# A change to a kernel

A Trainium2 kernel in raw Bass. Each change is traced through the code before it is run; then its result is given, and at the end why.

## The inputs

From the reference program:

~~~python
kernel_name = 'mk_conv_preact_d2_conv_nchw64_r2_238195'
~~~

The reference program's inputs, by name, type and shape:

~~~text
x: float32 [4, 32, 128, 128]
L0_conv_W_in: float32 [255, 32]
L0_conv_W_dw: float32 [85, 1, 3, 3]
L0_conv_fft_weight: float32 [85, 1, 1, 8, 5]
L0_conv_W_out: float32 [32, 85]
L1_conv_W_in: float32 [255, 32]
L1_conv_W_dw: float32 [85, 1, 3, 3]
L1_conv_fft_weight: float32 [85, 1, 1, 8, 5]
L1_conv_W_out: float32 [32, 85]
~~~

## The kernel

This version passes the check below.

~~~python
from contextlib import ExitStack
import numpy as np
import concourse.bass as bass
import concourse.mybir as mybir
F32 = mybir.dt.float32
F16 = mybir.dt.float16
I32 = mybir.dt.int32
ALU = mybir.AluOpType
ACT = mybir.ActivationFunctionType
AX = mybir.AxisListType
RMAX = bass.bass_isa.ReduceOp.max
LAYERS = 2
B, C, H, W = 4, 32, 128, 128
HID = 85
P = 8
TH, TW = 16, 8
PIX = TH * TW
STRIPS = W // TW
TPS = H // TH
POS = STRIPS * TPS
SC = (H + 2) * TW
SW = H * TW
ROWS = H // STRIPS
GC = B * HID
XS = 16.0
WS = 32.0
BS = 256.0
US = 1 / 128
SS = XS * WS
UNROLL = 2 * TPS
EPS = 1e-5
HI, LO = 0, 1
A, BB, T = range(3)
KINDS = 3
GROUPS = [((HI, 0, HI), (HI, 1, HI)),
          ((HI, 0, LO), (HI, 1, LO)),
          ((LO, 0, HI), (LO, 1, HI)),
          ((HI, -1, HI), (HI, -1, LO))]
PASSES = [(A, -1), (A, 0), (A, 1), (BB, -1), (BB, 0), (BB, 1), (T, -1)]
NPASS = len(PASSES)
ORDER = (0, 1, -1)
PROJECTIONS = 3
TAPS = 11
PLACED = PROJECTIONS + TAPS
PAIRS_HI = [(k, b) for k in (0, 1, 3) for b in range(B)]
PAIRS_LO = [(2, b) for b in range(B)]
THIRDS = [(k, b) for b in range(B) for k in range(3)]
PAIRS = len(PAIRS_HI) + len(PAIRS_LO)
FIRST_LOADS = [(PAIRS_HI[q::3], PAIRS_LO[q::3], THIRDS[q::3]) for q in range(3)]
def build(nc, x_in, w_raw, w_fft, w_out, basis, inverse, eye32, fold, y_out):
    ctx = ExitStack()
    with ctx:
        def sb(name, shape, dt=F32):
            return ctx.enter_context(nc.sbuf_tensor(name, shape, dt))
        def sem(name):
            return ctx.enter_context(nc.semaphore(name))
        x = sb("x", [128, H, W])
        xn = sb("xn", [128, H, TW + 2])
        parts = [sb(f"parts{i}", [128, 2, 3, SC], F16) for i in range(2)]
        stack = [sb(f"stack{i}", [128, KINDS, B, SC], F16) for i in range(2)]
        yo = [sb(f"yo{i}", [128, SW]) for i in range(2)]
        bas = sb("bas", [128, 2, 128], F16)
        inv = sb("inv", [128, 2, 128], F16)
        id32 = sb("id32", [128, 128])
        fold_sb = sb("fold_sb", [P * (P // 2 + 1), 128])
        raw = [sb(f"raw{i}", [128, 12 * HID]) for i in range(LAYERS)]
        win = [r[:, 0:3 * HID] for r in raw]
        wdw = [r[:, 3 * HID:] for r in raw]
        fft = [sb(f"fft{i}", [P * (P // 2 + 1), HID]) for i in range(LAYERS)]
        vh = sb("vh", [128, 9, HID], F16)
        vl = sb("vl", [128, 9, HID], F16)
        wh = sb("wh", [128, 3 * HID], F16)
        wl = sb("wl", [128, 3 * HID], F16)
        amax = sb("amax", [128, 3, LAYERS])
        amaxr = sb("amaxr", [128, 3, LAYERS])
        tops = sb("tops", [128, 2, LAYERS])
        p2 = sb("p2", [128, 2, LAYERS])
        ip2 = sb("ip2", [128, 2, LAYERS])
        cw = [sb(f"cw{i}", [128, NPASS, HID], F16) for i in range(LAYERS)]
        pw = [sb(f"pw{i}", [128, 2, HID], F16) for i in range(LAYERS)]
        weff = [sb(f"weff{i}", [128, HID]) for i in range(LAYERS)]
        wo = [sb(f"wo{i}", [HID, C]) for i in range(LAYERS)]
        gsc = [sb(f"gsc{i}", [128, 1]) for i in range(LAYERS)]
        osc = [sb(f"osc{i}", [128, 1]) for i in range(LAYERS)]
        st = sb("st", [128, 2 * STRIPS, 6])
        mv = sb("mv", [128, 2])
        ve = sb("ve", [128, 1])
        power = sb("power", [128, 1])
        nr = sb("nr", [128, 4])
        rstd = sb("rstd", [128, 1])
        uh = sb("uh", [128, 2, GC], F16)
        ul = sb("ul", [128, 2, GC], F16)
        g = sb("g", [128, 2, GC])
        y32 = sb("y32", [128, 2, GC])
        yh = sb("yh", [128, 2, GC], F16)
        yl = sb("yl", [128, 2, GC], F16)
        f = sb("f", [128, 2, GC])
        ft = sb("ft", [HID, 2, B * 128])
        def bank(name):
            return ctx.enter_context(nc.psum_tensor(name, [128, 512], F32))
        ps_s = [bank("ps_s0"), bank("ps_s1")]
        ps_u = [bank("ps_u0"), bank("ps_u1")]
        ps_g, ps_z, ps_ft, ps_o = (bank(n) for n in ("ps_g", "ps_z", "ps_ft", "ps_o"))
        s_const = sem("s_const")
        s_basis = sem("s_basis")
        s_w = [sem(f"s_w{i}") for i in range(LAYERS)]
        s_wo = sem("s_wo")
        s_x = [sem(f"s_x{i}") for i in range(STRIPS)]
        s_zero = sem("s_zero")
        s_amax = sem("s_amax")
        s_all = sem("s_all")
        s_fold = sem("s_fold")
        s_weff = sem("s_weff")
        s_chain = sem("s_chain")
        s_ready = sem("s_ready")
        s_scaled = sem("s_scaled")
        s_merged = sem("s_merged")
        s_wh = sem("s_wh")
        s_wl = sem("s_wl")
        s_vh = sem("s_vh")
        s_vl = sem("s_vl")
        s_var = sem("s_var")
        s_root = sem("s_root")
        s_power = sem("s_power")
        s_edge = sem("s_edge")
        s_xn = sem("s_xn")
        s_xh = sem("s_xh")
        s_xl = sem("s_xl")
        s_stk = [[sem(f"s_stk_{kind}{i}") for kind in ("pairs", "thirds")] for i in range(2)]
        s_first = [[sem(f"s_first_{kind}_{q}") for kind in ("pairs", "thirds")] for q in ("act", "pool")]
        s_u = sem("s_u")
        s_uh = sem("s_uh")
        s_ul = sem("s_ul")
        s_z = sem("s_z")
        s_y = sem("s_y")
        s_yh = sem("s_yh")
        s_yl = sem("s_yl")
        s_gate = sem("s_gate")
        s_gelu = sem("s_gelu")
        s_s = sem("s_s")
        s_f = sem("s_f")
        s_ftp = sem("s_ftp")
        s_ft = sem("s_ft")
        s_o = sem("s_o")
        s_res = sem("s_res")
        s_out = [sem(f"s_out{i}") for i in range(2)]
        block = ctx.enter_context(nc.Block())
        def need(eng, semaphore, value):
            if not isinstance(value, int) or value > 0:
                eng.wait_ge(semaphore, value)
        LEAD = 3
        FIRST = 4
        ITERS = (POS - LEAD - FIRST) // UNROLL - 1
        TAIL = FIRST + ITERS * UNROLL
        def schedule(eng, step):
            for i in range(-LEAD, FIRST):
                step(i, 0, True)
            with eng.Fori(0, ITERS) as it:
                for i in range(FIRST, FIRST + UNROLL):
                    step(i, it, False)
            for i in range(TAIL, POS + 4):
                step(i, 0, True)
        def live(i, offset, edge):
            return not edge or 0 <= i + offset < POS
        def staged(i, parts_of_a_strip):
            if i < FIRST:
                s, at = 1, 2 * (i + LEAD)
                mine = [p for p in (at, at + 1) if p in parts_of_a_strip.values()]
                if i == FIRST - 1:
                    mine = [p for p in parts_of_a_strip.values() if p >= at]
                return s, mine
            s, at = i // TPS + 1 + (i % TPS >= FIRST), (i - FIRST) % TPS
            return s, [parts_of_a_strip[at]] if at in parts_of_a_strip and s < STRIPS else []
        def load_pair(eng, s, load, loaded):
            k, b = load
            (part, dx, _), (part2, dx2, _) = GROUPS[k]
            src = parts[s % 2][C * b:C * b + C, part, dx + 1:dx2 + 2, :]
            if dx2 == dx:
                src = src.broadcast_to([C, 2, SC])
            eng.dma_start(stack[s % 2][C * k:C * k + C, A:BB + 1, b, :], src).then_inc(loaded, 16)
        def load_third(eng, s, load, loaded):
            k, b = load
            eng.dma_start(stack[s % 2][C * k:C * k + C, T, b, 0:SC - TW * k],
                          parts[s % 2][C * b:C * b + C, LO, 0, TW * k:SC]).then_inc(loaded, 16)
        def load_strip(eng, l, s, loads, loaded):
            hi, lo, thirds = loads
            need(eng, s_s, l * POS + (s - 1) * TPS)
            for k in (0, 1, 3):
                _, (_, dx, _) = GROUPS[k]
                eng.wait_ge(s_xh, 3 * (l * STRIPS + s) + ORDER.index(dx) + 1)
                for load in hi:
                    if load[0] == k:
                        load_pair(eng, s, load, loaded[0])
            eng.wait_ge(s_xl, 3 * (l * STRIPS + s) + ORDER.index(1) + 1)
            for load in lo:
                load_pair(eng, s, load, loaded[0])
            eng.wait_ge(s_xl, 3 * (l * STRIPS + s) + ORDER.index(-1) + 1)
            for load in thirds:
                load_third(eng, s, load, loaded[1])
        def store(sp, s):
            sp.wait_ge(s_res, (LAYERS - 1) * POS + (s + 1) * TPS)
            sp.dma_start(y_out[:, s * SW:(s + 1) * SW], yo[s % 2][:, :]).then_inc(s_out[s % 2], 16)
        @block.sync
        def _(sp):
            def load_weights(l):
                sp.dma_start(raw[l][:, :], w_raw[l]).then_inc(s_w[l], 16)
                sp.dma_start(fft[l][:, :], w_fft[l]).then_inc(s_w[l], 16)
            for s in range(STRIPS):
                if s == 1:
                    load_weights(0)
                    load_weights(1)
                    sp.dma_start(fold_sb[:, :], fold).then_inc(s_basis, 16)
                sp.dma_start(x[:, ROWS * s:ROWS * s + ROWS, :].rearrange("p r w -> p (r w)"),
                             x_in[:, ROWS * W * s:ROWS * W * (s + 1)]).then_inc(s_x[s], 16)
            sp.dma_start(bas[:, :, :], basis).then_inc(s_const, 16)
            sp.dma_start(inv[:, :, :], inverse).then_inc(s_const, 16)
            sp.dma_start(id32[:, :], eye32).then_inc(s_const, 16)
            for l in range(LAYERS):
                sp.dma_start(wo[l][:, :], w_out[l]).then_inc(s_wo, 16)
            for l in range(LAYERS):
                load_strip(sp, l, 0, FIRST_LOADS[0], s_stk[0])
                for s in range(1, STRIPS):
                    load_strip(sp, l, s, (PAIRS_HI, PAIRS_LO, THIRDS), s_stk[s % 2])
                    if l == LAYERS - 1 and s >= 2:
                        store(sp, s - 2)
            for s in (STRIPS - 2, STRIPS - 1):
                store(sp, s)
            for parity in s_out:
                sp.wait_ge(parity, 16 * STRIPS // 2)
        @block.tensor
        def _(pe):
            mm = nc.tensor.matmul
            pe.wait_ge(s_basis, 16)
            for l in range(LAYERS):
                pe.wait_ge(s_w[l], 32)
                mm(ps_u[l][:, 0:HID], fold_sb[:, :], fft[l][:, :], start=True, stop=True).then_inc(s_fold, 1)
            pe.wait_ge(s_const, 48)
            for l in range(LAYERS):
                base = l * POS
                def step(i, it, edge, l=l, base=base):
                    n = base + i + UNROLL * it
                    s = ps_s[i % 2]
                    def pixels(kind, i, b, dy, rows=128):
                        at = TW * (1 + TH * (i % TPS) + dy)
                        return stack[(i // TPS) % 2][0:rows, kind, b, at:at + PIX]
                    def conv(b):
                        for m, (kind, dy) in enumerate(PASSES):
                            rows = 3 * C if kind == T else 128
                            mm(s[:, HID * b:HID * (b + 1)], pixels(kind, i, b, dy, rows), cw[l][0:rows, m, :],
                               start=(b == 0 and m == 0), stop=False)
                    def project(bank, which, i, images):
                        for b in images:
                            t = mm(bank[:, HID * b:HID * (b + 1)], pixels(A, i, b, 0), pw[l][:, which, :],
                                   start=(b == 0), stop=(b == B - 1))
                        return t
                    def stacks_loaded(s, kind):
                        def count(loads):
                            return (len(loads[0] + loads[1]), len(loads[2]))[kind]
                        usual = count((PAIRS_HI, PAIRS_LO, THIRDS))
                        strips = l * (STRIPS // 2) + s // 2 + 1 + it
                        less = 0 if s % 2 else (l + 1) * (usual - count(FIRST_LOADS[0]))
                        pe.wait_ge(s_stk[s % 2][kind], strips * (16 * usual) - 16 * less)
                        if s == 0:
                            for q in (1, 2):
                                pe.wait_ge(s_first[q - 1][kind], (l + 1) * 16 * count(FIRST_LOADS[q]))
                    if live(i, 0, edge):
                        need(pe, s_f, n - 1)
                        if i % TPS == 0:
                            stacks_loaded(i // TPS, 1)
                        if i == 0:
                            pe.wait_ge(s_ready, PLACED * (l + 1))
                            pe.wait_ge(s_wo, 16 * LAYERS)
                        conv(0)
                    if live(i, -2, edge):
                        k = i % 2
                        need(pe, s_f, n - 1)
                        need(pe, s_ft, n - 2)
                        for b in range(B):
                            t = nc.tensor.transpose(ps_ft[0:HID, b * 128:(b + 1) * 128],
                                                    f[:, k, HID * b:HID * (b + 1)], id32[:, :])
                        t.then_inc(s_ftp, 1)
                    if live(i, 0, edge):
                        need(pe, s_gelu, n)
                        project(ps_g, 1, i, range(B // 2))
                        conv(1)
                    if live(i, 3, edge):
                        if (i + 3) % TPS == 0:
                            stacks_loaded((i + 3) // TPS, 0)
                        if i == -3:
                            pe.wait_ge(s_ready, PLACED * l + PROJECTIONS)
                            pe.wait_ge(s_weff, LAYERS)
                        need(pe, s_uh, n + 2)
                        need(pe, s_ul, n + 2)
                        project(ps_u[(i + 3) % 2], 0, i + 3, range(B)).then_inc(s_u, 1)
                    if live(i, 0, edge):
                        project(ps_g, 1, i, range(B // 2, B)).then_inc(s_gate, 1)
                        conv(2)
                    if live(i, 2, edge):
                        k = i % 2
                        need(pe, s_uh, n + 3)
                        need(pe, s_y, n + 2)
                        mm(ps_z[:, 0:GC], bas[:, 0, :], uh[:, k, :], start=True, stop=False)
                        mm(ps_z[:, 0:GC], bas[:, 1, :], uh[:, k, :], start=False, stop=False)
                        need(pe, s_ul, n + 3)
                        mm(ps_z[:, 0:GC], bas[:, 0, :], ul[:, k, :], start=False, stop=True).then_inc(s_z, 1)
                    if live(i, 0, edge):
                        conv(3)
                        k = i % 2
                        need(pe, s_yh, n + 1)
                        mm(s[:, 0:GC], inv[:, 0, :], yh[:, k, :], start=False, stop=False)
                        mm(s[:, 0:GC], inv[:, 1, :], yh[:, k, :], start=False, stop=False)
                        need(pe, s_yl, n + 1)
                        mm(s[:, 0:GC], inv[:, 0, :], yl[:, k, :], start=False, stop=True).then_inc(s_s, 1)
                    if live(i, -3, edge):
                        k = (i - 3) % 2
                        need(pe, s_ft, n - 2)
                        need(pe, s_res, n - 3)
                        for b in range(B):
                            o = mm(ps_o[C * b:C * b + C, 0:128], wo[l][:, :], ft[:, k, b * 128:(b + 1) * 128],
                                   start=True, stop=True)
                        o.then_inc(s_o, 1)
                schedule(pe, step)
        @block.scalar
        def _(act):
            def arrange(l):
                def rows(group):
                    return slice(C * group, C * group + C)
                def hi_of_projection():
                    act.wait_ge(s_scaled, l + 1)
                    need(act, s_ready, PLACED * l)
                    need(act, s_wl, l)
                    nc.scalar.activation(wh[:, :], win[l], ACT.Copy).then_inc(s_wh, 1)
                def hi_of_taps():
                    act.wait_ge(s_merged, l + 1)
                    need(act, s_vl, l)
                    nc.scalar.activation(vh[:, :, :].rearrange("p t o -> p (t o)"), wdw[l], ACT.Copy).then_inc(s_vh, 1)
                def copy(dst, src):
                    nc.scalar.activation(dst, src, ACT.Copy).then_inc(s_ready, 1)
                def taps(k, kind, first):
                    _, dx, part = GROUPS[k][kind]
                    copy(cw[l][rows(k), first:first + 3, :], (vh, vl)[part][rows(k), dx + 1::3, :])
                def projections():
                    act.wait_ge(s_wh, l + 1)
                    act.wait_ge(s_wl, l + 1)
                    for k, w in ((0, wh), (1, wl), (2, wh)):
                        copy(pw[l][rows(k), :, :], w[rows(k), HID:3 * HID].rearrange("p (a o) -> p a o", a=2))
                def pairs(kind):
                    act.wait_ge(s_vh, l + 1)
                    act.wait_ge(s_vl, l + 1)
                    for k in range(4):
                        taps(k, kind, 3 * kind)
                def thirds():
                    act.wait_ge(s_vh, l + 1)
                    for k in range(3):
                        copy(cw[l][rows(k), 6, :], vh[rows(k), 3 * k, :])
                return [hi_of_projection, hi_of_taps, projections, lambda: pairs(A), lambda: pairs(BB), thirds]
            act.wait_ge(s_zero, 4 + LAYERS)
            for piece in arrange(0):
                piece()
            for l in range(LAYERS):
                base = l * POS
                pieces = arrange(1) if l == 0 else []
                def hi_part(s, it, dx, l=l):
                    act.wait_ge(s_xn, l * STRIPS + s + 2 * it + 1)
                    if dx == ORDER[0]:
                        need(act, s_s, l * POS + (s - 2 + 2 * it) * TPS + 1 if l or s > 1 else 0)
                    nc.scalar.activation(
                        parts[s % 2][:, HI, 1 + dx, TW:TW + SW].rearrange("p (r w) -> p r w", w=TW),
                        xn[:, :, 1 + dx:1 + dx + TW], ACT.Copy).then_inc(s_xh, 1)
                for dx in ORDER:
                    hi_part(0, 0, dx)
                load_strip(act, l, 0, FIRST_LOADS[1], s_first[0])
                def step(i, it, edge, l=l, base=base, pieces=pieces):
                    n = base + i + UNROLL * it
                    if live(i, -2, edge):
                        need(act, s_ftp, n - 1)
                        need(act, s_o, n - 3)
                        nc.scalar.activation(ft[:, i % 2, :], ps_ft[0:HID, 0:B * 128], ACT.Copy).then_inc(s_ft, 1)
                    if live(i, 3, edge):
                        k = (i + 3) % 2
                        need(act, s_u, n + 4)
                        need(act, s_z, n + 2)
                        nc.scalar.activation(uh[:, k, :], ps_u[k][:, 0:GC], ACT.Copy, scale=US).then_inc(s_uh, 1)
                    if live(i, 0, edge):
                        need(act, s_gate, n + 1)
                        need(act, s_f, n - 1)
                        nc.scalar.activation(g[:, i % 2, :], ps_g[:, 0:GC], ACT.Gelu,
                                             scale=gsc[l][:, 0:1]).then_inc(s_gelu, 1)
                    if live(i, 2, edge):
                        need(act, s_y, n + 3)
                        need(act, s_s, n + 1)
                        nc.scalar.activation(yh[:, i % 2, :], y32[:, i % 2, :], ACT.Copy).then_inc(s_yh, 1)
                    s, mine = staged(i, {1: 1, 3: 3, 5: 5})
                    for part in mine:
                        hi_part(s, it, ORDER[part // 2])
                    if 0 < i - TAIL <= len(pieces):
                        pieces[i - TAIL - 1]()
                schedule(act, step)
        @block.gpsimd
        def _(pool):
            nc.gpsimd.memset(power[:, :], -0.5).then_inc(s_power, 1)
            pool.wait_ge(s_power, 1)
            pool.wait_ge(s_amax, 1)
            nc.gpsimd.partition_all_reduce(amaxr[:, :, :].rearrange("p a b -> p (a b)"), amax[:, :, :].rearrange("p a b -> p (a b)"),
                                           128, RMAX).then_inc(s_all, 1)
            for l in range(LAYERS):
                base = l * POS
                pool.wait_ge(s_var, l + 1)
                nc.gpsimd.tensor_tensor(nr[:, 0:1], ve[:, :], power[:, :], ALU.pow).then_inc(s_root, 1)
                load_strip(pool, l, 0, FIRST_LOADS[2], s_first[1])
                def step(i, it, edge, base=base):
                    n = base + i + UNROLL * it
                    if live(i, 2, edge):
                        k = i % 2
                        need(pool, s_s, n + 1)
                        need(pool, s_yh, n + 3)
                        nc.gpsimd.tensor_tensor(yl[:, k, :], y32[:, k, :], yh[:, k, :], ALU.subtract).then_inc(s_yl, 1)
                schedule(pool, step)
        @block.vector
        def _(dve):
            links = [0]
            v = nc.vector
            def link(ins):
                links[0] += 1
                ins.then_inc(s_chain, 1)
                dve.wait_ge(s_chain, links[0])
            def maxima():
                for l in range(LAYERS):
                    dve.wait_ge(s_w[l], 32)
                    for k, (rows, w) in enumerate(((128, win[l]), (128, wdw[l]), (P * (P // 2 + 1), fft[l][:, :]))):
                        last = v.tensor_reduce(amax[0:rows, k, l:l + 1], w, AX.X, ALU.max,
                                               apply_absolute_value=True)
                last.then_inc(s_amax, 1)
            def scales():
                dve.wait_ge(s_all, 1)
                v.tensor_scalar(tops[:, 0, :], amaxr[:, 0, :], 1e-30, None, ALU.max)
                link(v.scalar_tensor_tensor(tops[:, 1, :], amaxr[:, 1, :], 1e-30, amaxr[:, 2, :], ALU.max, ALU.max))
                link(v.tensor_scalar(p2[:, :, :].bitcast(I32), tops[:, :, :].bitcast(I32), 0x7F800000, None,
                                     ALU.bitwise_and))
                link(v.reciprocal(ip2[:, :, :], p2[:, :, :]))
                for l in range(LAYERS):
                    v.tensor_scalar(gsc[l][:, :], p2[:, 0, l:l + 1], 1.0 / SS, None, ALU.mult)
                    v.tensor_scalar(osc[l][:, :], p2[:, 0, l:l + 1], p2[:, 1, l:l + 1], 1.0 / SS, ALU.mult, ALU.mult)
            def prepare(l):
                taps = wdw[l].rearrange("p (t o) -> p t o", t=9)
                def scale():
                    v.tensor_scalar(win[l], win[l], ip2[:, 0, l:l + 1], WS, ALU.mult,
                                    ALU.mult).then_inc(s_scaled, 1)
                def merge():
                    dve.wait_ge(s_scaled, l + 1)
                    v.scalar_tensor_tensor(taps, taps, ip2[:, 1, l:l + 1],
                                           win[l][:, None, 0:HID].broadcast_to([128, 9, HID]),
                                           ALU.mult, ALU.mult).then_inc(s_merged, 1)
                def lo_of_projection():
                    dve.wait_ge(s_wh, l + 1)
                    need(dve, s_ready, PLACED * l)
                    v.tensor_tensor(wl[:, :], win[l], wh[:, :], ALU.subtract).then_inc(s_wl, 1)
                def lo_of_taps():
                    dve.wait_ge(s_vh, l + 1)
                    v.tensor_tensor(vl[:, :, :], taps, vh[:, :, :], ALU.subtract).then_inc(s_vl, 1)
                return [scale, merge, lo_of_projection, lo_of_taps]
            def spectra():
                for l in range(LAYERS):
                    dve.wait_ge(s_fold, l + 1)
                    v.tensor_scalar(weff[l][:, :], ps_u[l][:, 0:HID], ip2[:, 1, l:l + 1], 1.0 / (BS * BS * US),
                                    ALU.mult, ALU.mult).then_inc(s_weff, 1)
            link(v.memset(amax[:, :, :], 0.0))
            for i in range(2):
                v.memset(parts[i][:, :, :, 0:TW], 0.0).then_inc(s_zero, 1)
                v.memset(parts[i][:, :, :, SC - TW:SC], 0.0).then_inc(s_zero, 1)
            for l in range(LAYERS):
                v.memset(pw[l][:, :, :], 0.0).then_inc(s_zero, 1)
            early = {1: [maxima], 6: [scales], 7: prepare(0)[:2], 9: [spectra], 10: prepare(0)[2:3],
                     11: prepare(0)[3:]}
            for s in range(STRIPS):
                for piece in early.get(s, []):
                    piece()
                dve.wait_ge(s_x[s], 16)
                for h in range(2):
                    row = ROWS * s + ROWS // 2 * h
                    last = v.bn_stats(st[:, 2 * s + h, :],
                                      x[:, row:row + ROWS // 2, :].rearrange("p r w -> p (r w)"))
            link(last)
            for l in range(LAYERS):
                base = l * POS
                link(v.bn_aggr(mv[:, :], st[:, :, :].rearrange("p a b -> p (a b)")))
                v.tensor_scalar(ve[:, :], mv[:, 1:2], EPS, None, ALU.add).then_inc(s_var, 1)
                dve.wait_ge(s_root, l + 1)
                link(v.tensor_scalar(nr[:, 1:2], nr[:, 0:1], nr[:, 0:1], ve[:, 0:1], ALU.mult, ALU.mult))
                link(v.tensor_scalar(nr[:, 2:3], nr[:, 1:2], -0.5, 1.5, ALU.mult, ALU.add))
                link(v.tensor_scalar(rstd[:, :], nr[:, 2:3], nr[:, 0:1], XS, ALU.mult, ALU.mult))
                def norm(s, it, l=l):
                    if s == 0:
                        need(dve, s_xl, 3 * l * STRIPS)
                        v.memset(xn[:, :, 0], 0.0).then_inc(s_edge, 1)
                        dve.wait_ge(s_edge, 2 * l + 1)
                    need(dve, s_xl, 3 * (l * STRIPS + s + 2 * it))
                    left, right = (1 if s == 0 else 0), TW + (1 if s == STRIPS - 1 else 2)
                    if s == STRIPS - 1:
                        v.memset(xn[:, :, right], 0.0).then_inc(s_edge, 1)
                        dve.wait_ge(s_edge, 2 * l + 2)
                    v.tensor_scalar(xn[:, :, left:right], x[:, :, bass.ds(TW * s + 2 * TW * it + left - 1, right - left)],
                                    mv[:, 0:1], rstd[:, 0:1], ALU.subtract, ALU.mult).then_inc(s_xn, 1)
                def lo_part(s, it, dx, l=l):
                    dve.wait_ge(s_xn, l * STRIPS + s + 2 * it + 1)
                    dve.wait_ge(s_xh, 3 * (l * STRIPS + s + 2 * it) + ORDER.index(dx) + 1)
                    part = parts[s % 2][:, :, 1 + dx, TW:TW + SW].rearrange("p a (r w) -> p a r w", w=TW)
                    v.tensor_tensor(part[:, LO], xn[:, :, 1 + dx:1 + dx + TW], part[:, HI],
                                    ALU.subtract).then_inc(s_xl, 1)
                def strip_stats(s, it=0):
                    for h in range(2):
                        row = H // 2 * h
                        last = v.bn_stats(st[:, bass.ds(2 * s + h + 4 * it, 1), :].rearrange("p a b -> p (a b)"),
                                          x[:, row:row + H // 2, bass.ds(TW * s + 2 * TW * it, TW)])
                    return last
                norm(0, 0)
                for dx in ORDER:
                    lo_part(0, 0, dx)
                pieces = prepare(1) if l == 0 else []
                def step(i, it, edge, l=l, base=base, pieces=pieces):
                    n = base + i + UNROLL * it
                    if live(i, -1, edge):
                        k = (i - 1) % 2
                        need(dve, s_s, n)
                        need(dve, s_gelu, n)
                        need(dve, s_ftp, n - 2)
                        v.tensor_tensor(f[:, k, :], ps_s[k][:, 0:GC], g[:, k, :], ALU.mult).then_inc(s_f, 1)
                    if live(i, -4, edge):
                        q = i - 4
                        need(dve, s_o, n - 3)
                        if l == LAYERS - 1 and q % TPS == 0:
                            need(dve, s_out[(q // TPS) % 2], 16 * (q // TPS // 2 + it))
                        xv = x[:, TH * (q % TPS):TH * (q % TPS) + TH, bass.ds(TW * (q // TPS) + 2 * TW * it, TW)]
                        at = PIX * (q % TPS)
                        yv = xv if l + 1 < LAYERS else yo[(q // TPS) % 2][:, at:at + PIX].rearrange("p (r w) -> p r w", w=TW)
                        v.scalar_tensor_tensor(yv, ps_o[:, 0:128].rearrange("p (r w) -> p r w", w=TW),
                                               osc[l][:, 0:1], xv, ALU.mult, ALU.add).then_inc(s_res, 1)
                        if l + 1 < LAYERS and i % TPS == 3:
                            dve.wait_ge(s_res, n - 3)
                            last = strip_stats(i // TPS - 1, it)
                            if i == POS + 3:
                                link(last)
                    s, mine = staged(i, {0: 0, 2: 2, 4: 4, 6: 6})
                    for part in mine:
                        if part == 0:
                            norm(s, it)
                        else:
                            lo_part(s, it, ORDER[part // 2 - 1])
                    if live(i, 3, edge):
                        k = (i + 3) % 2
                        need(dve, s_uh, n + 4)
                        need(dve, s_z, n + 2)
                        v.scalar_tensor_tensor(ul[:, k, :], ps_u[k][:, 0:GC], US, uh[:, k, :],
                                               ALU.mult, ALU.subtract).then_inc(s_ul, 1)
                    if live(i, 2, edge):
                        k = i % 2
                        need(dve, s_z, n + 3)
                        need(dve, s_yl, n + 1)
                        v.tensor_tensor(y32[:, k, :].rearrange("p (b o) -> p b o", b=B),
                                        ps_z[:, 0:GC].rearrange("p (b o) -> p b o", b=B),
                                        weff[l][:, None, :].broadcast_to([128, B, HID]),
                                        ALU.mult).then_inc(s_y, 1)
                    if 0 <= i - TAIL < len(pieces):
                        pieces[i - TAIL]()
                schedule(dve, step)
def fourier():
    yy, xx = np.meshgrid(np.arange(P), np.arange(P), indexing="ij")
    comps, sources, seen = [], [], set()
    for kh in range(P):
        for kw in range(P // 2 + 1):
            if (kh, kw) in seen:
                continue
            mirror = ((-kh) % P, (-kw) % P)
            seen |= {(kh, kw), mirror}
            theta = 2 * np.pi * (kh * yy + kw * xx) / P
            src = [(kh, kw), mirror] if kw in (0, P // 2) else [(kh, kw)]
            if mirror == (kh, kw):
                comps.append(np.cos(theta) / P)
                sources.append(src[:1])
            else:
                for wave in (np.cos(theta), np.sin(theta)):
                    comps.append(wave * np.sqrt(2) / P)
                    sources.append(src)
    assert len(comps) == P * P
    return np.stack([c.reshape(-1) for c in comps], 1), sources
def constants():
    basis, sources = fourier()
    full = np.zeros((PIX, PIX))
    for pix in range(PIX):
        r, c = divmod(pix, TW)
        full[pix, (r // P) * P * P:(r // P + 1) * P * P] = basis[(r % P) * P + c]
    full *= BS
    def split(m):
        hi = m.astype(np.float16)
        return hi, (m - hi.astype(np.float64)).astype(np.float16)
    fold = np.zeros((P * (P // 2 + 1), 128), np.float32)
    for k, src in enumerate(sources):
        for kh, kw in src:
            fold[kh * (P // 2 + 1) + kw, [k, P * P + k]] += 1.0 / len(src)
    return {"basis": np.stack(split(full), 1), "inverse": np.stack(split(full.T), 1), "eye32": np.eye(128, dtype=np.float32),
            "fold": fold}
def kernel(**inputs):
    import concourse.bacc as bacc
    from concourse.bass_utils import run_bass_kernel_spmd
    arrays = {"x": np.ascontiguousarray(np.asarray(inputs["x"]).reshape(B * C, H * W))}
    for l in range(LAYERS):
        raw = {k: np.asarray(inputs[f"L{l}_conv_{k}"]) for k in ("W_in", "W_dw", "fft_weight", "W_out")}
        w_in = np.tile(raw["W_in"].T, (B, 1))
        w_dw = np.broadcast_to(raw["W_dw"].reshape(HID, 9).T.reshape(9 * HID), (B * C, 9 * HID))
        arrays[f"w_raw{l}"] = np.ascontiguousarray(np.concatenate([w_in, w_dw], 1))
        arrays[f"w_fft{l}"] = np.ascontiguousarray(raw["fft_weight"].reshape(HID, -1).T)
        arrays[f"w_out{l}"] = np.ascontiguousarray(raw["W_out"].T)
    arrays.update(constants())
    nc = bacc.Bacc("TRN2", target_bir_lowering=False, num_devices=1)
    ap = {k: nc.dram_tensor("in_" + k, a.shape, mybir.dt.from_np(a.dtype), kind="ExternalInput").ap()
          for k, a in arrays.items()}
    y = nc.dram_tensor("out_y", (B * C, H * W), F32, kind="ExternalOutput").ap()
    per_layer = [[ap[f"{k}{l}"] for l in range(LAYERS)] for k in ("w_raw", "w_fft", "w_out")]
    build(nc, ap["x"], *per_layer, ap["basis"], ap["inverse"], ap["eye32"], ap["fold"], y)
    got = run_bass_kernel_spmd(nc, [{"in_" + k: a for k, a in arrays.items()}], core_ids=[0])
    y = got.results[0]["out_y"].reshape(B, C, STRIPS, H, TW)
    return np.ascontiguousarray(y.transpose(0, 1, 3, 2, 4)).reshape(B, C, H, W)
~~~

## The check

Each version is built for the chip and then run in the instruction-level simulator with its race detector on. The run must end, and the outputs must be finite and agree with the reference within bounds. A version can fail by a data race, a semaphore race, a deadlock, NaN or inf, wrong values, a read of memory that it has not written, or a refusal by the build. The simulator fills memory that was never written with NaN and refuses most reads of bytes that still belong to an earlier tile. The race detector takes semaphore waits and drains, with what follows from them, as order. Queue order serves between TensorE's matmuls and transposes, except in the row-tile case below; on another engine it does not order a compute instruction's write after an earlier compute instruction's read, whatever the distance. It also counts as data races, when nothing orders them, two engines on one PSUM bank and 32-partition quadrant, reads included; two matmuls from different row tiles of one tiling mode into one bank and quadrant; and two Pool instructions in which different Q7 cores both read or both write the same 16 partitions, the cores being counted from each operand's start partition. A wait on an engine's compute instruction covers its earlier compute instructions. Most reads of SBUF or PSUM bytes last written under another tensor's name are refused, padding included.

## Change 1, to the kernel above

~~~diff
--- before.py
+++ after.py
@@ -163,13 +163,10 @@
         def live(i, offset, edge):
             return not edge or 0 <= i + offset < POS
         def staged(i, parts_of_a_strip):
-            if i < FIRST:
-                s, at = 1, 2 * (i + LEAD)
-                mine = [p for p in (at, at + 1) if p in parts_of_a_strip.values()]
-                if i == FIRST - 1:
-                    mine = [p for p in parts_of_a_strip.values() if p >= at]
-                return s, mine
-            s, at = i // TPS + 1 + (i % TPS >= FIRST), (i - FIRST) % TPS
+            if i < 0:
+                at = 2 * (i + LEAD)
+                return 1, [p for p in parts_of_a_strip.values() if at <= p < at + 2 or i == -1 and p > at]
+            s, at = i // TPS + 2, i % TPS
             return s, [parts_of_a_strip[at]] if at in parts_of_a_strip and s < STRIPS else []
         def load_pair(eng, s, load, loaded):
             k, b = load
~~~

### Trace

1. The diff has one hunk, in `staged`. The branch `if i < FIRST` (pairs of parts for strip 1, with a catch-all at i = 3) becomes `if i < 0` with a catch-all at i = -1. The steady formula becomes `s, at = i // TPS + 2, i % TPS`. Callers are ACT (`{1: 1, 3: 3, 5: 5}`, `hi_part`) and DVE (`{0: 0, 2: 2, 4: 4, 6: 6}`, `norm` and `lo_part`). Buffers touched include `x` (read), `xn` and `parts[0/1]`; semaphores: `s_xn`, `s_xh`, `s_xl`, `s_s`, and `s_edge` in strip 15's `norm`.

2. Constants: STRIPS = 16, TPS = 8, POS = 128, UNROLL = 16, ITERS = 121 // 16 - 1 = 6, TAIL = 4 + 96 = 100. The prologue runs i = -3..3, the loop i = 4..19, the tail i = 100..131.

3. Does every strip still get each part once? Strip 1: DVE takes 0 at i = -3, 2 at i = -2, then 4 and 6 at i = -1, 6 coming through `i == -1 and p > at` with at = 4. ACT takes 1, 3, 5 at i = -3, -2, -1. Strip 2 takes i = 0..7. In the loop, i = 4..7 is strip 2 parts 4..7, i = 8..15 strip 3, i = 16..19 strip 4 parts 0..3; the next trip starts at strip 2 + 2 = 4, part 4. The tail starts with i = 100: s = 14, at = 4; strip 15 runs at i = 104..111; s = 16 is dropped. Coverage is complete, and strip 15 is staged with a static index, so its edge memset applies.

4. Are `parts` and `xn` overwritten too early? `hi_part` keeps `need(act, s_s, l * POS + (s - 2 + 2 * it) * TPS + 1 ...)`. For strip 2 at i = 1 this is s_s >= 1, already covered by `need(act, s_s, n + 1)` = 2 in that ACT step. The first position of strip s-2 follows both stack waits, so its loads from `parts` have landed. `norm` keeps `need(dve, s_xl, 3 * (l * STRIPS + s + 2 * it))`, and each `lo_part` follows its `s_xh`, so `xn` readers are finished.

5. Does the earlier `norm` meet the residual's writes to `x`? Norm of strip s now runs at i = 8(s-2) and reads columns from 8s-1; strip s-1 is first rewritten at i = 8(s-1) + 4. The read is earlier than before, and `lo_part`'s wait on `s_xn` completes it before that write.

6. Is each wait reachable with the prologue's new placement? Order within a step matters. DVE runs f, residual, staged parts, then ul, then y32 with `s_y`. ACT runs ft, uh, g, yh, and only then its staged parts.

7. Layer 0, i = -3: DVE does `norm(1)`, then ul. ACT does uh, then part 1, giving s_xh = 4 (strip 0 gave 3). At i = -2, DVE part 2 waits s_xh >= 3 + 0 + 1 = 4, met by ACT's previous step. It then computes y32 for position 0, s_y = 1. ACT waits s_y >= n + 3 = 1, writes yh, and does part 3: s_xh = 5.

8. i = -1 on DVE: part 4 is `lo_part(1, 0, ORDER[1])`, waiting s_xh >= 5, met. Part 6 is `lo_part(1, 0, ORDER[2])`, executing `dve.wait_ge(s_xh, ...)` with 3 + 2 + 1 = 6. The sixth increment is ACT's part 5, `hi_part(1, 0, ORDER[2])`, at the end of ACT's step i = -1.

9. i = -1 on ACT: `live(-1, 2, True)` holds (position 1), so before staging ACT executes `need(act, s_y, n + 3)` with n = -1, that is s_y >= 2. The only increment of `s_y` is DVE's y32; the second is the one at i = -1, after the staged parts of that step. DVE is stopped at s_xh >= 6 ahead of it.

10. Can another increment break the cycle? `s_xh` rises only in `hi_part`, and all calls are on ACT in program order; `s_y` rises only in the y32 instruction. PE and Pool increment neither. In the earlier placement part 6 fell at i = 0, one step after part 5, so DVE had already issued y32 of step -1. Steady parts in the new version keep that one-step lag; only the catch-all at i = -1 puts 5 and 6 in one step.

11. Weighing: storage reuse, strip coverage and `x` ordering hold. The cycle DVE (s_xh >= 6) to ACT (s_y >= 2) to DVE occurs on every schedule in layer 0's prologue, before any output is stored. The forecast is a deadlock.

Verdict before the run: it deadlocks (chance of passing: 3 in 100).

### Result

The version deadlocked.

~~~text
DeadlockException: Deadlock detected!
simulate(): machine quiescent with 44 timeline(s) still parked — deadlock:
  core 0 I-104: parked on SemWait { wait: SyncWait { sync_type: semaphore, id: 139, ant_name: Some("s_xh"), wait_mode: sem_ge_imm, wait_value: Some(6), wait_reg: None }, receive_overhead_ns: 0 }
  core 0 I-1238: parked on SemWait { wait: SyncWait { sync_type: semaphore, id: 153, ant_name: Some("s_y"), wait_mode: sem_ge_imm, wait_value: Some(2), wait_reg: None }, receive_overhead_ns: 29 }
~~~

## Trying a fix

Step 9 of the trace already found this. I-104 on `s_xh` at 6 is DVE's part 6, I-1238 on `s_y` at 2 is ACT's wait ahead of part 5, both at i = -1. A repair must run part 5 a step before part 6, still before strip 2.

~~~diff
--- before.py
+++ after.py
@@ -165,6 +165,5 @@
         def staged(i, parts_of_a_strip):
             if i < 0:
-                at = 2 * (i + LEAD)
-                return 1, [p for p in parts_of_a_strip.values() if at <= p < at + 2 or i == -1 and p > at]
+                return 1, [p for p in parts_of_a_strip.values() if p in ((0, 1), (2, 3, 5), (4, 6))[i + LEAD]]
             s, at = i // TPS + 2, i % TPS
             return s, [parts_of_a_strip[at]] if at in parts_of_a_strip and s < STRIPS else []
~~~

ACT now does parts 3 and 5 at i = -2, after `s_y` >= 1, which DVE reaches needing only `s_xh` >= 4 from ACT's step -3. So `s_xh` is 6 without a second `s_y`, and DVE's parts 4 and 6 at i = -1 pass. Strip 1 is complete before `norm` of strip 2 at i = 0. The remaining risk is a race from the earlier steady staging that the deadlock hid; the waits on `s_s` and `s_xl` appear to cover it. Chance of passing: 90 in 100.

The patched version passed the check.

The pass confirms that the cycle is gone and no race appeared; it was not run on a chip. The patch cures the fault without adding a wait; ACT's step -2 now holds two parts. "is DVE's part 6" and "is ACT's wait" are unproven: the messages name no engine, and SP also waits for `s_xh` at 6 and PE for `s_y` at 2. "must" is too strong: `hi_part` ahead of yh could serve. "needing only" omits `s_uh` >= 2 and `s_z` >= 1.

## Why change 1 failed

The rule follows from the code: a wait holds the engine's later instructions, so engines lock when, around a cycle, each waits for a count that cannot be reached without an increment that sits behind the next one's wait. Before the change, DVE's part 6 fell at i = 0, since 2 * (0 + 3) = 6, one step after ACT's part 5. The Trainium skill's page on debugging hangs lists unsatisfiable semaphore waits as a cause, so a chip would hang too (not run).

The trace in hindsight. Steps 8 to 10 decided the case and hold: the producer of part 6's input and its consumer shared a step, and no other engine raises either count. The failing run settles only the cycle; the strip coverage and earlier `norm` of steps 3 to 5 were not settled by it. The patched version keeps the steady staging and every strip's coverage, moving only part 5 of strip 1 to i = -2, and passed.

To carry over. When work staged across two engines is squeezed into fewer steps, check each producer and consumer pair that now shares a step against the order of waits inside that step on both engines, the shortened prologue first.
